# Start-up order of the first projections: weight turns on the vector engine, high halves on the scalar engine, and the waits in front of the first matmuls

A Trainium2 kernel in raw Bass, reviewed for correctness before it was run.

## The reference

~~~python
import numpy as np
import jax
import jax.numpy as jnp
def _softmax(x, axis=-1):
    return jax.nn.softmax(x, axis=axis)
def _gelu(x):
    return jax.nn.gelu(x, approximate=True)
def _silu(x):
    return jax.nn.silu(x)
def _sigmoid(x):
    return jax.nn.sigmoid(x)
def _layernorm(x, axis=-1, eps=1e-05):
    m = jnp.mean(x, axis=axis, keepdims=True)
    v = jnp.var(x, axis=axis, keepdims=True)
    return (x - m) / jnp.sqrt(v + eps)
def _scatter_add(tgt, idx, src, axis=0):
    return tgt.at[idx].add(src)
def _segment_sum(src, seg, n):
    return jax.ops.segment_sum(src, seg, n)
kernel_name = 'mk_decoder_postln_d1_seqx_r4_81af96'
def setup_inputs(seed: int=0):
    np.random.seed(seed)
    _w = jnp.asarray
    def _rec_inputs():
        import jax
        import jax.numpy as jnp
        _rk = jax.random.key(seed)
        x = 7.22e-05 + 1 * jax.random.normal(jax.random.fold_in(_rk, 1), (4, 512, 512), jnp.float32)
        _lenS = 512 - jax.random.randint(jax.random.fold_in(_rk, 7), (4,), 0, max(1, 512 // 4) + 1, jnp.int32)
        _lenS2 = 512 - jax.random.randint(jax.random.fold_in(_rk, 8), (4,), 0, max(1, 512 // 4) + 1, jnp.int32)
        _ctx_2048P = jax.random.normal(jax.random.fold_in(_rk, 11), (4, 16, 512), jnp.float32)
        _ctx_2048c = jax.random.dirichlet(jax.random.fold_in(_rk, 511), 0.3 * jnp.ones((16,), jnp.float32), (4, 512))
        _ctx_2048t = jnp.einsum('bsk,bkd->bsd', _ctx_2048c, _ctx_2048P)
        _ctx_2048t = _ctx_2048t * jax.lax.rsqrt(jnp.mean(jnp.square(_ctx_2048t)) + 1e-12) * 0.953939
        ctx_2048 = 4.13588e-05 + 0.999923 * (_ctx_2048t + 0.3 * jax.random.normal(jax.random.fold_in(_rk, 611), (4, 512, 512), jnp.float32))
        return (x, ctx_2048)
    x, ctx_2048 = _rec_inputs()
    def _L0_attn_setup():
        import jax, jax.numpy as jnp
        import numpy as np
        key = jax.random.key(seed)
        ks = jax.random.split(key, 5)
        B, S, D = (1, 1024, 512)
        H, Dh = (16, 128)
        scale = 1.0 / np.sqrt(D).astype(np.float32)
        return {'x': jax.random.normal(ks[0], (B, S, D), dtype=jnp.float32), 'W_K': jax.random.normal(ks[1], (H, Dh, D), dtype=jnp.float32) * scale, 'W_Q': jax.random.normal(ks[2], (H, Dh, D), dtype=jnp.float32) * scale, 'W_V': jax.random.normal(ks[3], (H, Dh, D), dtype=jnp.float32) * scale, 'W_O': jax.random.normal(ks[4], (D, H * Dh), dtype=jnp.float32) * scale}
    _L0_attn_all = _L0_attn_setup()
    _L0_attn_in = {k: v for k, v in _L0_attn_all.items() if k in ('W_K', 'W_Q', 'W_V', 'W_O')}
    del _L0_attn_all
    def _L0_xattn_setup():
        import jax, jax.numpy as jnp
        import numpy as np
        N_HEAD = 8
        key = jax.random.key(seed)
        k1, k2, k3 = jax.random.split(key, 3)
        B, D, L = (4, 256, 512)
        q = jax.random.normal(k1, (B, D, L), dtype=jnp.float32)
        k = jax.random.normal(k2, (B, D, L), dtype=jnp.float32)
        v = jax.random.normal(k3, (B, D, L), dtype=jnp.float32)
        gamma = jnp.ones((), dtype=jnp.float32)
        return {'q': q, 'k': k, 'v': v, 'gamma': gamma}
    _L0_xattn_all = _L0_xattn_setup()
    _L0_xattn_in = {k: v for k, v in _L0_xattn_all.items() if k in ('gamma',)}
    del _L0_xattn_all
    def _L0_ffn_setup():
        import jax, jax.numpy as jnp
        import numpy as np
        EPS = 1e-08
        def rms_norm(x, eps=EPS):
            mean = jnp.mean(x, axis=-1, keepdims=True)
            var = jnp.var(x, axis=-1, keepdims=True)
            return (x - mean) / jnp.sqrt(var + eps)
        def activation_quant(x):
            s = 127.0 / jnp.max(jnp.abs(x), axis=-1, keepdims=True)
            return jnp.clip(jnp.round(s * x), -128, 127) / s
        def ternary_matmul(x, w):
            return jnp.matmul(x, jnp.sign(w).T)
        key = jax.random.key(seed)
        k0, k1, k2, k3 = jax.random.split(key, 4)
        B, S, D, H = (4, 512, 512, 2048)
        x = jax.random.normal(k0, (B, S, D), dtype=jnp.float32)
        W_g = jax.random.normal(k1, (H, D), dtype=jnp.float32) * 0.01
        W_u = jax.random.normal(k2, (H, D), dtype=jnp.float32) * 0.01
        W_d = jax.random.normal(k3, (D, H), dtype=jnp.float32) * 0.01
        return {'x': x, 'W_g': W_g, 'W_u': W_u, 'W_d': W_d}
    _L0_ffn_all = _L0_ffn_setup()
    _L0_ffn_in = {k: v for k, v in _L0_ffn_all.items() if k in ('W_g', 'W_u', 'W_d')}
    del _L0_ffn_all
    return {'x': x, 'ctx_2048': ctx_2048, 'L0_attn_W_K': _L0_attn_in['W_K'], 'L0_attn_W_Q': _L0_attn_in['W_Q'], 'L0_attn_W_V': _L0_attn_in['W_V'], 'L0_attn_W_O': _L0_attn_in['W_O'], 'L0_xattn_gamma': _L0_xattn_in['gamma'], 'L0_ffn_W_g': _L0_ffn_in['W_g'], 'L0_ffn_W_u': _L0_ffn_in['W_u'], 'L0_ffn_W_d': _L0_ffn_in['W_d']}
def reference(x, ctx_2048, L0_attn_W_K, L0_attn_W_Q, L0_attn_W_V, L0_attn_W_O, L0_xattn_gamma, L0_ffn_W_g, L0_ffn_W_u, L0_ffn_W_d):
    import jax
    import jax.numpy as jnp
    def _L0_attn_ref(x, W_K, W_Q, W_V, W_O):
        import jax, jax.numpy as jnp
        import numpy as np
        b, pos, d_model = x.shape
        d_head = W_K.shape[1]
        k = jnp.einsum('ihd,bpd->biph', W_K, x)
        q = jnp.einsum('ihd,bpd->biph', W_Q, x)
        v = jnp.einsum('ihd,bpd->biph', W_V, x)
        scores = jnp.einsum('biph,biqh->biqp', k, q)
        mask = jnp.tril(jnp.ones((pos, pos), dtype=x.dtype))
        masked = scores * mask - jnp.float32(10000000000.0) * (1.0 - mask)
        attn = jax.nn.softmax(masked / jnp.sqrt(jnp.float32(d_head)), axis=-1)
        z = jnp.einsum('biqp,biph->biqh', attn, v)
        z_flat = jnp.transpose(z, (0, 2, 1, 3)).reshape(b, pos, -1)
        out = jnp.einsum('df,bqf->bqd', W_O, z_flat)
        return out
    def _L0_xattn_ref(q, k, v, gamma):
        import jax, jax.numpy as jnp
        import numpy as np
        N_HEAD = 8
        B, Dq, Lq = q.shape
        Dv, Lk = (v.shape[-2], v.shape[-1])
        h = N_HEAD
        dq = Dq // h
        dv = Dv // h
        qh = q.reshape(B, h, dq, Lq)
        kh = k.reshape(B, h, dq, Lk)
        vh = v.reshape(B, h, dv, Lk)
        scale = 1.0 / jnp.sqrt(jnp.asarray(dq, dtype=q.dtype))
        qk = jnp.einsum('bhdq,bhdl->bhql', qh, kh) * scale
        sm = jax.nn.softmax(qk, axis=-1)
        ret = jnp.einsum('bhql,bhdl->bhdq', sm, vh)
        ret = ret.reshape(B, Dv, Lq)
        return gamma * ret
    def _L0_ffn_ref(x, W_g, W_u, W_d):
        import jax, jax.numpy as jnp
        import numpy as np
        EPS = 1e-08
        def rms_norm(x, eps=EPS):
            mean = jnp.mean(x, axis=-1, keepdims=True)
            var = jnp.var(x, axis=-1, keepdims=True)
            return (x - mean) / jnp.sqrt(var + eps)
        def activation_quant(x):
            s = 127.0 / jnp.max(jnp.abs(x), axis=-1, keepdims=True)
            return jnp.clip(jnp.round(s * x), -128, 127) / s
        def ternary_matmul(x, w):
            return jnp.matmul(x, jnp.sign(w).T)
        xq = activation_quant(rms_norm(x))
        g = jax.nn.silu(ternary_matmul(xq, W_g))
        u = ternary_matmul(xq, W_u)
        p = g * u
        return ternary_matmul(p, W_d)
    x = _layernorm(x + _L0_attn_ref(x, L0_attn_W_K, L0_attn_W_Q, L0_attn_W_V, L0_attn_W_O), axis=-1)
    x = _layernorm(x + _L0_xattn_ref(x, ctx_2048, ctx_2048, L0_xattn_gamma), axis=-1)
    x = _layernorm(x + _L0_ffn_ref(x, L0_ffn_W_g, L0_ffn_W_u, L0_ffn_W_d), axis=-1)
    return x
_drawn_inputs = setup_inputs
def setup_inputs(seed=0):
    import zlib
    import numpy as np
    out = dict(_drawn_inputs(seed))
    spreads = {}
    factors = {}
    for name, (base, spread) in spreads.items():
        noise = np.random.default_rng([zlib.crc32(name.encode()), seed]).standard_normal(out[name].shape)
        drawn = base * np.exp(spread * noise) if base else spread * noise
        out[name] = jnp.asarray(drawn.astype(out[name].dtype))
    for name, factor in factors.items():
        out[name] = (out[name] * factor).astype(out[name].dtype)
    return out
~~~

## The kernel before

This version passed the check below.

Parts that the change does not touch are left out, as marked.

~~~python
import math
from contextlib import ExitStack
from dataclasses import dataclass
import numpy as np
import concourse.bass as bass
from concourse import mybir
F32 = mybir.dt.float32
F32R = mybir.dt.float32r
BF16 = mybir.dt.bfloat16
ALU = mybir.AluOpType
ACT = mybir.ActivationFunctionType
AX = mybir.AxisListType
P = 128
B, S, D = 4, 512, 512
H, DH = 16, 128
XH, XD = 8, 64
HID = 2048
NT = S // P
NC = D // P
NHT = HID // P
SPLIT = ((0, 0), (0, 1), (1, 0))
SCALE = 1.0 / math.sqrt(DH)
XSCALE = 1.0 / math.sqrt(XD)
MASKED = -1.0e10
NORM_APPLY = 7
LN_EPS = 1e-5
FFN_EPS = 1e-8
ROUND = 1.5 * 2.0 ** 23
def chunk_of(x, c):
    return x.rearrange("p (n c) -> p c n", c=NC)[:, c, :]
class Norm:
    def __init__(self, ctx, nc, name):
        sb = lambda n, shape: ctx.enter_context(nc.sbuf_tensor(f"{name}_{n}", shape, F32))
# ... lines 34 to 37 left out
        sem = lambda n: ctx.enter_context(nc.semaphore(f"{name}_{n}"))
# ... lines 39 to 55 left out
class Plan:
    K = 1024
    def __init__(self, ctx, nc, kib):
        self.nc = nc
        self.slab = ctx.enter_context(nc.sbuf_tensor("plan", [P, kib * self.K // 4], F32))
# ... lines 61 to 70 left out
class ContextRows:
    def __init__(self, ctx, nc, context, gamma):
        sb = lambda n, shape: ctx.enter_context(nc.sbuf_tensor(n, shape, F32))
        sem = lambda n: ctx.enter_context(nc.semaphore(n))
        self.context, self.gamma_in = context, gamma
        self.tiles = context.rearrange("b (t p) d -> p (b t) d", p=P)
        self.kept = nc.dram_tensor("context_halves", (B, S, 2, D), F32).ap()
# ... lines 78 to 110 left out
class Signs:
    def __init__(self, ctx, nc):
        sem = lambda n: ctx.enter_context(nc.semaphore(n))
        self.gu = [nc.dram_tensor(f"sign_{n}_kept", (P, NC, HID), BF16).ap() for n in ("g", "u")]
        self.d = nc.dram_tensor("sign_d_kept", (P, NHT * D), F32).ap()
# ... lines 116 to 118 left out
    def load_part(self, sp, n):
        c, half = n // 2, slice(n % 2 * HID // 2, (n % 2 + 1) * HID // 2)
        for out, x in ((self.gT, self.gu[0]), (self.uT, self.gu[1])):
            sp.dma_start(out[:, c, half], x[:, c, half]).then_inc(self.loaded, 16)
def norm_stats(nc, dve, k, norm, tiles, eps, n, first=False):
    if not first:
        wait_apart(dve, k, norm.done, n)
# ... lines 126 to 129 left out
def norm_var(nc, dve, k, norm, eps, n):
# ... lines 131 to 135 left out
    nc.vector.tensor_scalar(norm.var[:], norm.mv[:, :, 1], eps, None, ALU.add).then_inc(norm.var_ready, 1)
def norm_apply(nc, dve, norm, tiles, outs, n, each=False):
    dve.wait_ge(norm.rstd_ready, n + 1)
    for t, x in enumerate(tiles):
        last = nc.vector.tensor_scalar(outs[t], x, norm.mv[:, t, 0:1], norm.rstd[:, t:t + 1],
                                       ALU.subtract, ALU.mult)
        if each or t == NT - 1:
            last.then_inc(norm.done, 1)
def norm_beside(nc, dve, k, norm, tiles, outs, eps, n, u, first=False):
    if u == 0 and not first:
        dve.wait_ge(norm.done, n)
# ... lines 147 to 164 left out
def attention(nc, ctx, plan, banks, x_in, wk, wq, wv, wo, wg, wu, wd, acc, signs, rows, k, norm, cross):
    x_v = x_in.rearrange("b (t p) d -> p (b t) d", p=P)
    E, R = 4, 32
    AHEAD = 3
    ITEMS = H * B
    BEGIN = ["x0", "x1", "x2", "x3", "k0", "x4", "x5", "q0", "x6", "x7", "v0", "s0",
# ... lines 171 to 173 left out
    NPAIR = P * NT * (NT + 1) // 2
    NPROB = NT * (NT + 1) // 2
    PCOLS, VCOLS = NPROB * R, NT * R
    SLAB = PCOLS + VCOLS
    p_at = [sum(NT - u for u in range(j)) for j in range(NT)]
    TURNS = ((0, 0, 1), (1, 0, 2), (2, 0, 2), (2, 2, 1), (3, 0, 2), (3, 2, 2))
    sb = lambda n, shape, dt=F32: ctx.enter_context(nc.sbuf_tensor(n, shape, dt))
    sem = lambda n: ctx.enter_context(nc.semaphore(n))
    halves_of = lambda n, kib, step, shape: [plan.at(f"{n}_{p}", kib + step * i, shape, F32R) for i, p in enumerate(("hi", "lo"))]
    raw = dict(zip(("wk", "wq", "wv", "wo"), rows.nat))
    xT = halves_of("xT", 0, 32, [P, NC, B * S])
    wT = {n: halves_of(f"{n}T", kib, 2, [P, D]) for n, kib in (("wk", 64), ("wq", 68), ("wv", 72), ("wo", 84))}
    w_turned = {n: plan.at(f"{n}_turned", 76 + 2 * i, [P, D]) for i, n in enumerate(raw)}
    kT = halves_of("kT", 88, 2, [P, S])
# ... lines 188 to 202 left out
    scratch = [nc.dram_tensor(f"turned_scratch{i}", (P, E, SLAB), F32).ap() for i in range(2)]
    k_bank, q_bank, v_bank, z_bank = banks[0:4]
    s_bank = banks[4:8]
    FIRST = ITEMS - B
    Z_BANK = (z_bank, k_bank, z_bank, k_bank)
    X_BANK = {t: s_bank[t] if t < NT else (z_bank, s_bank[0], z_bank, s_bank[1])[t % NT] for t in range(B * NT)}
    x_loaded = [sem(f"x_loaded{t}") for t in range(B * NT)]
    w_loaded = {n: sem(f"{n}_loaded") for n in raw}
    w_turn = {n: sem(f"{n}_turn_done") for n in raw}
    w_hi = {n: sem(f"{n}_hi") for n in raw}
    w_lo = {n: sem(f"{n}_lo") for n in raw}
    f_loaded = {n: sem(f"{n}_loaded") for n in ("wg", "wu", "wd")}
    f_turn, signed, signs_kept = sem("ffn_turned"), sem("ffn_signed"), signs.kept
    xt_full, xt_hi, xt_lo = sem("xt_full"), sem("xt_hi"), sem("xt_lo")
    k_full, k_hi, k_lo = sem("k_full"), sem("k_hi"), sem("k_lo")
    q_full, q_hi, q_lo = sem("q_full"), sem("q_hi"), sem("q_lo")
# ... lines 219 to 248 left out
    def sync(sp):
        def exchange(i, par, loads=None, landing=0):
# ... lines 251 to 255 left out
            if landing:
                sp.wait_ge(w_lo["wo"], H)
            elif not isinstance(i, int):
                sp.wait_ge(p_lo, i)
# ... lines 260 to 273 left out
        for t in range(2 * NT, B * NT):
            load_x(t)
        for name, w in (("wk", wk), ("wq", wq), ("wv", wv)):
            sp.wait_ge(w_turn[name], 1)
            load_projection(sp, name, w, 1)
# ... lines 279 to 282 left out
        def keep_signs(h, m):
            wait_apart(sp, k, signed, h * 3 + (m + 2))
            if m < 2:
                sp.dma_start(signs.gu[m][:, :, bass.ds(h * P, P)], sign_gu[m][:]).then_inc(signs_kept, 16)
            else:
                sp.dma_start(signs.d[:, bass.ds(h * D, D)], sign_d[:]).then_inc(signs_kept, 16)
        def loads(h, b, more):
            if not more:
                for name in {1: ("wk", "wq"), 2: ("wv",), 3: ("wo",)}.get(b, ()) if h < H - 1 else ():
                    sp.wait_ge(w_turn[name], H)
                    rows.load_tile(sp, 0, tuple(raw).index(name))
# ... lines 294 to 299 left out
            if b == 1 and more:
                wait_apart(sp, k, w_turn["wq"], h + 2)
                load_projection(sp, "wk", wk, h + 2)
                load_projection(sp, "wq", wq, h + 2)
            if b == 2:
# ... lines 305 to 325 left out
        for b in range(B):
            step(H - 2, b, False)
        loads(H - 1, 0, False)
        exchange(FIRST + 2, 0, lambda: loads(H - 1, 1, False), landing=1)
        loads(H - 1, 2, False)
        exchange(FIRST + 3, 1)
        keep_signs(H - 1, 0)
# ... lines 333 to 341 left out
        rows.keep_halves(sp, halves, k, H - 1)
        sp.wait_ge(o_added, H * B * NT)
    def by_chunk(x):
        return x.rearrange("p (a c s) -> p c a s", a=E, c=NC)
    def weight_views(name, part):
        tmp = w_turned[name][:]
        out = wT[name][part][:]
        if name == "wo":
            return tmp, out
        return by_chunk(tmp), out.rearrange("p (c a s) -> p c a s", c=NC, a=E)
    def gpsimd(pool):
        def weight_lo(name, n):
            pool.wait_ge(w_hi[name], n)
            tmp, out = weight_views(name, 1)
            hi = weight_views(name, 0)[1]
            nc.gpsimd.tensor_tensor(out, tmp, hi.bitcast(F32), ALU.subtract).then_inc(w_lo[name], 1)
        def halves_lo(i, par, landing=0):
            pool.wait_ge(pv_hi, i * 2 + 1)
            nc.gpsimd.tensor_tensor(v[par][1][:], landed_values(landing), v[par][0][:].bitcast(F32), ALU.subtract).then_inc(v_lo, 1)
            pool.wait_ge(pv_hi, i * 2 + 2)
            nc.gpsimd.tensor_tensor(pT[par][1][:], landed_probs(landing), pT[par][0][:].bitcast(F32), ALU.subtract).then_inc(p_lo, 1)
        make_constants(nc, pool, k)
        for name in ("wk", "wq", "wv"):
            weight_lo(name, 1)
        halves_lo(0, 0)
        def step(h, b):
            if b == 0:
                weight_lo("wk", h + 2)
                weight_lo("wo", h + 1)
            if b == 1:
                weight_lo("wv", h + 2)
            halves_lo(h * B + b + 1, (b + 1) % 2)
            if b == 0:
                weight_lo("wq", h + 2)
            if b == 3:
                rows.split(nc, pool, halves, k, h)
        with pool.Fori(0, H - 1) as h:
            for b in range(B):
                step(h, b)
        weight_lo("wo", H)
        halves_lo(FIRST + 1, 1)
        pool.wait_ge(v_full, ITEMS)
        cross.clear_values(pool)
        halves_lo(FIRST + 2, 0, 1)
        norm_gpsimd(nc, pool, norm, k.minus_half, 0)
        halves_lo(FIRST + 3, 1)
        rows.split(nc, pool, halves, k, H - 1)
        pool.wait_ge(rows.split_done, H + 1)
        cross.begin_gpsimd(pool)
    def tensor(pe):
        def project(name, b, bank, full):
            w = wT[name]
            n = 0
            for wp, xp in SPLIT:
                for c in range(NC):
                    n += 1
                    last = nc.tensor.matmul(bank[:], w[wp][:, c * P:(c + 1) * P], xT[xp][:, c, b * S:(b + 1) * S],
                                            start=(n == 1), stop=(n == 3 * NC))
            last.then_inc(full, 1)
        def scores():
            for t in range(NT):
                for n, (qp, kp) in enumerate(SPLIT):
                    last = nc.tensor.matmul(s_bank[t][:, 0:(t + 1) * P], qT[qp][:, t * P:(t + 1) * P],
                                            kT[kp][:, 0:(t + 1) * P], start=(n == 0), stop=(n == 2))
                last.then_inc(scores_full, 1)
        def values_product(i, b, bank):
            if not isinstance(i, int):
                pe.wait_ge(z_lo, i + 1)
            elif i > FIRST + 1:
                pe.wait_ge(z_lo, i)
            else:
                pe.wait_ge(z_lo, FIRST + 1)
            pe.wait_ge(v_lo, i + 1)
            pe.wait_ge(p_lo, i + 1)
            n = 0
            for j in range(NT):
                for vp, pp in SPLIT:
                    n += 1
                    last_mm = nc.tensor.matmul(bank[:, j * P:S].rearrange("p (t a s) -> p t a s", a=E, s=R),
                                               v[b % 2][vp][:, j].rearrange("p a s -> p (a s)"),
                                               pT[b % 2][pp][:].rearrange("p a (n s) -> p n a s", s=R)[:, p_at[j]:p_at[j] + NT - j],
                                               start=(n == 1), stop=(n == 3 * NT))
            last_mm.then_inc(z_full, 1)
        def output_product(i, second=0):
            pe.wait_ge(z_lo, i + 2)
            for t in range(NT):
                if isinstance(i, int) and i > FIRST:
                    pe.wait_ge(o_added, (i - 1) * NT + (t + 1))
                for n, (zp, wp) in enumerate(SPLIT):
                    last_mm = nc.tensor.matmul(s_bank[t][:], zT[second][zp][:, t * P:(t + 1) * P], wT["wo"][wp][:],
                                               start=(n == 0), stop=(n == 2))
                last_mm.then_inc(o_full, 1)
        pe.wait_ge(k.ready, 1)
        for name in BEGIN:
            what, n = name[0], int(name[1:])
            if what == "x":
                pe.wait_ge(x_loaded[n], 16)
                if n in (5, 7):
                    pe.wait_ge(xt_lo, (n + 1) // 3)
                elif n > NT and n % 2 == 0:
                    pe.wait_ge(xt_lo, n - 1)
                elif n > 2 * NT:
                    pe.wait_ge(logits_ready, (n // NT - 1) * NT)
                for c in range(NC):
                    last = nc.tensor.transpose(X_BANK[n][:, c * P:(c + 1) * P], chunk_of(acc[:, n, :], c), k.ident[:])
                last.then_inc(xt_full, 1)
            elif what == "s":
                pe.wait_ge(q_lo, n + 1)
                pe.wait_ge(xt_lo, (n + 2) * NT)
                scores()
            else:
                full, free, bank = {"k": (k_full, k_lo, k_bank), "q": (q_full, q_lo, q_bank), "v": (v_full, v_turn, v_bank)}[what]
                if n == 0:
                    pe.wait_ge(w_lo["w" + what], 1)
                else:
                    pe.wait_ge(free, n)
                pe.wait_ge(xt_lo, (n + 1) * NT)
                project("w" + what, n, bank, full)
        def step(h, b):
            i = h * B + b
            nb = (b + AHEAD) % B
            new = nb == 0
            pe.wait_ge(k_lo, i + AHEAD)
            if new:
                pe.wait_ge(w_lo["wk"], h + 2)
            project("wk", nb, k_bank, k_full)
            values_product(i, b, z_bank)
            pe.wait_ge(q_lo, i + AHEAD)
            if new:
                pe.wait_ge(w_lo["wq"], h + 2)
            project("wq", nb, q_bank, q_full)
            if b == 0:
                pe.wait_ge(w_lo["wo"], h + 1)
            pe.wait_ge(logits_ready, i * NT + AHEAD * NT)
            output_product(i)
            pe.wait_ge(v_turn, i + AHEAD)
            if new:
                pe.wait_ge(w_lo["wv"], h + 2)
            project("wv", nb, v_bank, v_full)
            pe.wait_ge(k_lo, i + AHEAD + 1)
            pe.wait_ge(q_lo, i + AHEAD + 1)
            pe.wait_ge(o_added, i * NT + NT)
            scores()
        with pe.Fori(0, H - 1) as h:
            for b in range(B):
                step(h, b)
        pe.wait_ge(k_lo, ITEMS - 1)
        project("wk", B - 1, k_bank, k_full)
        pe.wait_ge(q_lo, ITEMS - 1)
        project("wq", B - 1, q_bank, q_full)
        pe.wait_ge(v_turn, ITEMS - 1)
        project("wv", B - 1, v_bank, v_full)
        pe.wait_ge(k_lo, ITEMS)
        pe.wait_ge(q_lo, ITEMS)
        pe.wait_ge(o_added, FIRST * NT)
        scores()
        pe.wait_ge(w_lo["wo"], H)
        values_product(FIRST, 0, Z_BANK[0])
        values_product(FIRST + 1, 1, Z_BANK[1])
        pe.wait_ge(logits_ready, ITEMS * NT)
        output_product(FIRST, 0)
        output_product(FIRST + 1, 1)
        pe.wait_ge(v_turn, ITEMS)
        values_product(FIRST + 2, 2, Z_BANK[2])
        for pair in range(2):
            cross.transpose_values(pe, pair)
        output_product(FIRST + 2, 0)
        for pair in range(2, 4):
            cross.transpose_values(pe, pair)
        values_product(FIRST + 3, 3, Z_BANK[3])
        for unit in range(3):
            cross.scores(pe, unit)
        output_product(FIRST + 3, 1)
        for unit in range(3, 8):
            cross.scores(pe, unit)
        pe.wait_ge(o_added, H * B * NT)
        cross.begin_tensor(pe)
    def scalar(act):
        def hi(out, bank, done):
            nc.scalar.copy(out, bank[:]).then_inc(done, 1)
        def weight_hi(name, n):
            act.wait_ge(w_turn[name], n)
            tmp, out = weight_views(name, 0)
            nc.scalar.copy(out, tmp).then_inc(w_hi[name], 1)
        def exps(i, par):
            for t in range(NT):
                cols = slice(s_at[t], s_at[t] + (t + 1) * P)
                act.wait_ge(logits_ready, i * NT + (t + 1))
                nc.scalar.activation(probs[:, cols], probs[:, cols], ACT.Exp, bias=low[:, par, t:t + 1], scale=-1.0,
                                     accum_out=total[:, par, t:t + 1]).then_inc(exp_done, 1)
        def halves_hi(i, par, landing=0):
            act.wait_ge(landed, i * (16 * E) + 16 * E)
            nc.scalar.copy(v[par][0][:], landed_values(landing)).then_inc(pv_hi, 1)
            nc.scalar.copy(pT[par][0][:], landed_probs(landing)).then_inc(pv_hi, 1)
        def sign(h, m):
            act.wait_ge(f_turn, h * 3 + (m + 2))
            act.wait_ge(signs_kept, h * 48 + 1)
            if m < 2:
                out, x = sign_gu[m][:].rearrange("p c (a s) -> p c a s", a=E), by_chunk(f_turned[:])
            else:
                out, x = sign_d[:], f_turned[:]
            nc.scalar.activation(out, x, ACT.Sign).then_inc(signed, 1)
        load_projection(act, "wk", wk, 0)
        act.wait_ge(k.cleared, 1)
        nc.scalar.copy(k.unused[:, 15:16], k.ones[:, 0:1])
        load_projection(act, "wq", wq, 0)
        for name in BEGIN:
            what, n = name[0], int(name[1:])
            if what == "x":
                if n == 2:
                    weight_hi("wk", 1)
                act.wait_ge(xt_full, n + 1)
                nc.scalar.copy(xT[0][:, :, n * P:(n + 1) * P],
                               X_BANK[n][:].rearrange("p (c n) -> p c n", n=P)).then_inc(xt_hi, 1)
                if n == 3:
                    weight_hi("wq", 1)
                if n == 4:
                    weight_hi("wv", 1)
            elif what == "k":
                act.wait_ge(k_full, n + 1)
                hi(kT[0][:], k_bank, k_hi)
            elif what == "q":
                act.wait_ge(q_full, n + 1)
                hi(qT[0][:], q_bank, q_hi)
            elif what == "s" and n < 2:
                exps(n, n)
                if n == 1:
                    halves_hi(0, 0)
        def step(h, b):
            i = h * B + b
            exps(i + 2, (b + 2) % B)
            act.wait_ge(k_full, i + AHEAD + 1)
            hi(kT[0][:], k_bank, k_hi)
            if b == 0:
                weight_hi("wk", h + 2)
                weight_hi("wo", h + 1)
            if b == 1:
                weight_hi("wv", h + 2)
            if b >= 2:
                sign(h, b - 2)
            act.wait_ge(z_full, i + 1)
            hi(zT[0][0][:], z_bank, z_hi)
            halves_hi(i + 1, (b + 1) % 2)
            act.wait_ge(q_full, i + AHEAD + 1)
            hi(qT[0][:], q_bank, q_hi)
            if b == 0:
                weight_hi("wq", h + 2)
            if b == 3:
                sign(h, 2)
        with act.Fori(0, H - 1) as h:
            for b in range(B):
                step(h, b)
        def z_hi_of(b):
            act.wait_ge(z_full, FIRST + b + 1)
            hi(zT[b % 2][0][:], Z_BANK[b], z_hi)
        exps(FIRST + 2, 2)
        act.wait_ge(k_full, ITEMS)
        hi(kT[0][:], k_bank, k_hi)
        weight_hi("wo", H)
        halves_hi(FIRST + 1, 1)
        act.wait_ge(q_full, ITEMS)
        hi(qT[0][:], q_bank, q_hi)
        sign(H - 1, 0)
        exps(FIRST + 3, 3)
        z_hi_of(0)
        halves_hi(FIRST + 2, 0, 1)
# ... lines 608 to 615 left out
        for pair in range(2, 4):
            cross.values_hi(act, pair)
        z_hi_of(3)
        cross.begin_scalar(act)
    def vector(dve):
        def lo(parts, bank, hi_done, n, done):
            dve.wait_ge(hi_done, n)
            nc.vector.tensor_tensor(parts[1][:], bank[:], parts[0][:].bitcast(F32), ALU.subtract).then_inc(done, 1)
        def turn_views(out, x, chunked):
            if not chunked:
                return out, x
            return out.rearrange("p (a c s) -> p a c s", a=E, c=NC), x.rearrange("p (a r c) -> p a c r", a=E, c=NC)
        def turn_weight(name, n):
            if not isinstance(n, int) or n > 1:
                dve.wait_ge(w_lo[name], n - 1)
            dve.wait_ge(w_loaded[name], n * (16 * E))
            nc.vector.transpose(*turn_views(w_turned[name][:], raw[name][:], name != "wo")).then_inc(w_turn[name], 1)
        def turn_ffn(name, h, m):
            dve.wait_ge(signed, h * 3 + m + 1)
            dve.wait_ge(f_loaded[name], h * (16 * E) + 16 * E)
            nc.vector.transpose(*turn_views(f_turned[:], raw_ffn[:, m % 2, :], m < 2)).then_inc(f_turn, 1)
        def rows_of_scores(i, par):
            for t in range(NT):
                wait_apart(dve, k, scores_full, i * NT + (t + 1))
                n = (t + 1) * P
                nc.vector.tensor_tensor_reduce(
                    out=probs[:, s_at[t]:s_at[t] + n], in0=s_bank[t][:, 0:n],
                    in1=k.mask[:, S - n:S], scale=-SCALE, scalar=3.0e38, op0=ALU.add, op1=ALU.min,
                    accum_out=low[:, par, t:t + 1]).then_inc(logits_ready, 1)
        def turn_probs(i, par):
            for t, j, n in TURNS:
                dve.wait_ge(exp_done, i * NT + (t + 1))
                at = s_at[t] + j * P
                first = p_at[j] + t - j
                step = p_at[j + 1] - 1 - p_at[j] if n == 2 else 1
                last = nc.vector.transpose(
                    turned[:, :, 0:PCOLS].rearrange("p c (n s) -> p n c s", s=R)[:, first:first + step * (n - 1) + 1:step],
                    probs[:, at:at + n * P].rearrange("p (n c r) -> p n c r", c=E, r=R))
            last.then_inc(p_turn, 1)
        def turn_v(i, par):
            dve.wait_ge(v_full, i + 1)
            if not isinstance(i, int) or i > 0:
                dve.wait_ge(written, i * 16)
            nc.vector.transpose(turned[:, :, PCOLS:SLAB].rearrange("p c (j s) -> p j c s", j=NT),
                                v_bank[:].rearrange("p (j c r) -> p j c r", c=E, r=R)).then_inc(v_turn, 1)
        dve.wait_ge(k.ready, 1)
        start_at_one(nc, k, z_lo, signed, signs_kept, f_turn, rows.split_done)
        for name in BEGIN:
            what, n = name[0], int(name[1:])
            if what == "x":
                if n == 1:
                    turn_weight("wk", 1)
                if n == 3:
                    turn_weight("wq", 1)
                if n == 4:
                    turn_weight("wv", 1)
                if n == 8:
                    turn_weight("wo", 1)
                dve.wait_ge(xt_hi, n + 1)
                cols = slice(n * P, (n + 1) * P)
                nc.vector.tensor_tensor(xT[1][:, :, cols], X_BANK[n][:].rearrange("p (c n) -> p c n", n=P),
                                        xT[0][:, :, cols].bitcast(F32), ALU.subtract).then_inc(xt_lo, 1)
            elif what == "k":
                lo(kT, k_bank, k_hi, n + 1, k_lo)
            elif what == "q":
                if n > 0:
                    turn_probs(n - 1, (n - 1) % 2)
                lo(qT, q_bank, q_hi, n + 1, q_lo)
            elif what == "v":
                turn_v(n, n % 2)
            elif what == "s":
                rows_of_scores(n, n)
        def add_outputs(i, b):
            dve.wait_ge(exp_done, i * NT + NT)
            nc.vector.reciprocal(recip[:, b, :], total[:, b, :]).then_inc(recip_ready, 1)
            dve.wait_ge(recip_ready, i + 1)
            for t in range(NT):
                dve.wait_ge(o_full, i * NT + (t + 1))
                nc.vector.scalar_tensor_tensor(out=acc[:, b * NT + t, :], in0=s_bank[t][:], scalar=recip[:, b, t:t + 1],
                                               in1=acc[:, b * NT + t, :], op0=ALU.mult, op1=ALU.add).then_inc(o_added, 1)
        def step(h, b):
            i = h * B + b
            if b < 3:
                turn_weight(("wk", "wv", "wo")[b], h + 2)
            turn_probs(i + 2, b % 2)
            lo(kT, k_bank, k_hi, i + AHEAD + 1, k_lo)
            lo(zT[0], z_bank, z_hi, i + 1, z_lo)
            if b == 0:
                turn_weight("wq", h + 2)
            if b == 3:
                turn_ffn("wd", h, 2)
            lo(qT, q_bank, q_hi, i + AHEAD + 1, q_lo)
            add_outputs(i, b)
            if b in (1, 2):
                turn_ffn(("wg", "wu")[b - 1], h, b - 1)
            turn_v(i + AHEAD, (b + 1) % 2)
            rows_of_scores(i + AHEAD, (b + AHEAD) % B)
        with dve.Fori(0, H - 1) as h:
            for b in range(B):
                step(h, b)
        def z_lo_of(b):
            lo(zT[b % 2], Z_BANK[b], z_hi, FIRST + b + 1, z_lo)
        turn_probs(FIRST + 2, 0)
        lo(kT, k_bank, k_hi, ITEMS, k_lo)
        lo(qT, q_bank, q_hi, ITEMS, q_lo)
# ... lines 721 to 764 left out
def cross_attention(nc, ctx, plan, bank, acc, source, norm1, quant, signs, k):
    S_AHEAD, PT_AHEAD = 10, NT - 2
    NORM1_STATS, NORM1_VAR = (17, 21, 25, 29), 30
    nat, nat_loaded = source.nat, source.nat_loaded
    ITEMS, UNITS = B * XH, B * XH * NT
    PAIRS = XH // 2
    sb = lambda n, shape, dt=F32: ctx.enter_context(nc.sbuf_tensor(n, shape, dt))
    sem = lambda n: ctx.enter_context(nc.semaphore(n))
# ... lines 773 to 781 left out
    recip = sb("xprob_recip", [P, 4, NT])
    z_bank, score_bank, pt_bank = [bank[0], bank[3]], bank[1:3], bank[4:8]
    zeroed, applied = sem("x_zeroed"), sem("norm1_applied")
    first_applied, first_hi, first_lo = sem("norm1_first"), sem("xn_first_hi"), sem("xn_first_lo")
# ... lines 786 to 792 left out
    BEGIN_BANKS = (bank[1], bank[2], bank[3], bank[0])
    def bank_of(v):
        return BEGIN_BANKS[v % 4] if v < S_AHEAD else score_bank[v % 2]
    def ahead(b, h, d):
        return b + (h + d) // XH, (h + d) % XH
    N2_UNITS = NORM_APPLY + NT
    NQ_UNITS = 2 * N2_UNITS
    AMAX_UNITS = NQ_UNITS + NT
# ... lines 801 to 806 left out
    def value_bank(b, pair):
        return score_bank[pair % 2] if b < 0 else pt_bank[NT - 1]
    def is_item(b, h, *item):
        return (b, h) == item
# ... lines 811 to 902 left out
    def scores_tile(pe, b, h, t, v):
# ... lines 904 to 907 left out
        if t == 0:
            pe.wait_ge(source.halves_loaded[h % 2], b * (32 * PAIRS) + 32 * (h // 2 + 1))
            if v < 2 * NT:
                pe.wait_ge(first_lo, h + 1)
            else:
                pe.wait_ge(xs_loaded[h % 2], b * (32 * PAIRS) + 32 * (h // 2))
        for p in range(2):
# ... lines 915 to 1125 left out
class Quantiser:
    def __init__(self, ctx, nc, plan, acc, k, norm2, norm_q):
        sb = lambda n, shape, dt=F32: ctx.enter_context(nc.sbuf_tensor(n, shape, dt))
        sem = lambda n: ctx.enter_context(nc.semaphore(n))
# ... lines 1130 to 1190 left out
def ffn(nc, plan, bank, acc, signs, out, quant, k, norm3):
    out_v = out.rearrange("b (t p) d -> p (b t) d", p=P)
    gT, uT = signs.gT, signs.uT
    with ExitStack() as ctx:
        sb = lambda n, shape, dt=F32: ctx.enter_context(nc.sbuf_tensor(n, shape, dt))
        sem = lambda n: ctx.enter_context(nc.semaphore(n))
# ... lines 1197 to 1203 left out
        pT = [[plan.at(f"prod{i}_{p}", 50 + 4 * i + 2 * n, [P, S], F32R) for n, p in enumerate(("hi", "lo"))] for i in range(2)]
        g_bank, u_bank, y_bank = bank[0:2], bank[2:4], bank[4:8]
        wd_loaded = [sem(f"wd_loaded{t}") for t in range(0, NHT, 4)]
        row_ready, xqt_ready = sem("row_ready"), sem("xqt_ready")
# ... lines 1208 to 1212 left out
        X_BANKS = (g_bank[0], u_bank[0])
# ... lines 1214 to 1217 left out
        with nc.Block() as block:
# ... lines 1219 to 1230 left out
            def _(pool):
# ... lines 1232 to 1235 left out
                def batch(b, first, last):
                    for t in range(NHT):
# ... lines 1238 to 1242 left out
                        if t == NQ_STATS - 1 and not last:
                            norm_gpsimd(nc, pool, norm_q, k.minus_half, b + 1)
                batch(0, True, False)
                with pool.Fori(1, B - 1) as b:
                    batch(b, False, False)
                batch(B - 1, False, True)
                norm_gpsimd(nc, pool, norm3, k.minus_half, B - 1)
            @block.tensor
            def _(pe):
                def turn_x(b, first):
# ... lines 1253 to 1255 left out
                    for c in range(NC):
                        bank = X_BANKS[c // 2][:].bitcast(BF16)
                        for t in range(NT):
                            at = c % 2 * S + t * P
                            last = nc.tensor.transpose(bank[:, at:at + P], chunk_of(xq[:, t, :], c), k.ident16[:])
                        if c % 2 == 1:
                            last.then_inc(xqt_full, 1)
# ... lines 1263 to 1268 left out
                def gate_up(b, t):
                    i = t % 2
                    if t >= 2:
                        pe.wait_ge(prod_ready, b * NHT + (t - 1))
                    for w, bank in ((gT, g_bank[i]), (uT, u_bank[i])):
                        for c in range(NC):
                            last = nc.tensor.matmul(bank[:], w[:, c, t * P:(t + 1) * P], xqT[:, c, :], start=(c == 0), stop=(c == NC - 1))
                    last.then_inc(gu_full, 1)
                def down(b, t, first):
# ... lines 1278 to 1294 left out
                def batch(b, first, last):
# ... lines 1296 to 1299 left out
                    for t in range(NHT):
                        if t + 2 < NHT:
                            gate_up(b, t + 2)
                        if t == NHT - 2 and not last:
                            turn_x(b + 1, False)
                        down(b, t, first)
                        if t == NHT - 2 and not last:
                            spread_steps(b + 1)
                batch(0, True, False)
                with pe.Fori(1, B - 1) as b:
                    batch(b, False, False)
                batch(B - 1, False, True)
            @block.scalar
            def _(act):
# ... lines 1314 to 1329 left out
                def batch(b, first, last):
# ... lines 1331 to 1335 left out
                    if not last:
                        keep_xqT(b + 1)
                        keep_steps(b + 1)
                batch(0, True, False)
                with act.Fori(1, B - 1) as b:
                    batch(b, False, False)
                batch(B - 1, False, True)
            @block.vector
            def _(dve):
# ... lines 1345 to 1356 left out
                def batch(b, first, last):
# ... lines 1358 to 1362 left out
                    for t in range(NHT):
# ... lines 1364 to 1371 left out
                        if not last:
                            if t == N2_STATS:
                                quant.norm_2_stats(dve, b + 1, False)
                            if t == N2_APPLY:
                                quant.norm_2_apply(dve, b + 1)
                            if t == NQ_STATS:
                                quant.norm_q_stats(dve, b + 1, False)
                            if t == NQ_APPLY:
                                quant.norm_q_apply(dve, b + 1, False)
                            if t == LEVELS:
                                quant.row_amax(dve, b + 1)
                                quant.levels(dve, b + 1)
                            if t == SCALED:
                                quant.scale_up(dve, b + 1, False)
                            if t == QUANTISE:
                                quant.quantise(dve, b + 1, False)
                            if t == SPREAD:
                                quant.spread_out(dve, b + 1, False)
                        product(b, t)
                    tiles = tiles_of(b)
                    dve.wait_ge(step_kept, b + 1)
                    for t in range(NT):
# ... lines 1394 to 1396 left out
                        if last and t >= 1:
                            dve.wait_ge(y_added, b * NT + (t + 1))
                            nc.vector.bn_stats(norm3.stats[:, t - 1, :], tiles[t - 1])
                batch(0, True, False)
                with dve.Fori(1, B - 1) as b:
                    batch(b, False, False)
                batch(B - 1, False, True)
                tiles = tiles_of(B - 1)
                dve.wait_ge(y_added, B * NT + 1)
# ... lines 1406 to 1408 left out
class Constants:
    def __init__(self, ctx, nc):
        sb = lambda n, shape, dt=F32: ctx.enter_context(nc.sbuf_tensor(n, shape, dt))
# ... lines 1412 to 1419 left out
        self.cleared = ctx.enter_context(nc.semaphore("consts_cleared"))
        self.ready = ctx.enter_context(nc.semaphore("consts_ready"))
# ... lines 1422 to 1432 left out
def decoder_layer(nc, x, context, wk, wq, wv, wo, gamma, wg, wu, wd, out):
    with ExitStack() as ctx:
        acc = ctx.enter_context(nc.sbuf_tensor("acc", [P, B * NT, D], F32))
# ... lines 1436 to 1442 left out
        bank = [ctx.enter_context(nc.psum_tensor(f"bank{i}", [P, 512], F32)) for i in range(8)]
        cross, begin = cross_attention(nc, ctx, plan, bank, acc, rows, norms[0], quant, signs, k)
        self_attention = attention(nc, ctx, plan, bank, x, wk, wq, wv, wo, wg, wu, wd, acc, signs, rows, k, norms[0], begin)
        with nc.Block() as block:
            @block.sync
# ... lines 1448 to 1463 left out
            def _(dve):
                self_attention.vector(dve)
                cross.vector(dve)
        ffn(nc, plan, bank, acc, signs, out, quant, k, norms[3])
_INS = ["x", "ctx_2048", "L0_attn_W_K", "L0_attn_W_Q", "L0_attn_W_V", "L0_attn_W_O", "L0_xattn_gamma",
        "L0_ffn_W_g", "L0_ffn_W_u", "L0_ffn_W_d"]
def kernel(**inputs):
    import concourse.bacc as _bacc
    from concourse.bass_utils import run_bass_kernel_spmd as _run
    nc = _bacc.Bacc("TRN2", target_bir_lowering=False, num_devices=1)
    arrays, args = {}, []
    for name in _INS:
# ... lines 1476 to 1479 left out
        args.append(nc.dram_tensor(f"in_{name}_dram", a.shape, mybir.dt.from_np(a.dtype), kind="ExternalInput").ap())
    out = nc.dram_tensor("out_dram", (B, S, D), F32, kind="ExternalOutput").ap()
# ... lines 1482 to 1485 left out
~~~

## The change

The change shortens the start of the attention phase. The first K, Q and V projections no longer wait for every high and low half up front. `project` takes a `first` flag and waits before each of the three split products only for the halves that product reads. The weight turns on the vector engine and the `wk` high half on the scalar engine move later, so that the first x tiles pass through both engines without weight work in between.

~~~diff
--- before.py
+++ after.py
@@ -388,12 +388,15 @@
         rows.split(nc, pool, halves, k, H - 1)
         pool.wait_ge(rows.split_done, H + 1)
         cross.begin_gpsimd(pool)
     def tensor(pe):
-        def project(name, b, bank, full):
+        def project(name, b, bank, full, first=False):
             w = wT[name]
             n = 0
             for wp, xp in SPLIT:
+                if first:
+                    pe.wait_ge((w_lo if wp else w_hi)[name], 1)
+                    pe.wait_ge(xt_lo if xp else xt_hi, NT)
                 for c in range(NC):
                     n += 1
                     last = nc.tensor.matmul(bank[:], w[wp][:, c * P:(c + 1) * P], xT[xp][:, c, b * S:(b + 1) * S],
                                             start=(n == 1), stop=(n == 3 * NC))
@@ -450,14 +453,12 @@
                 pe.wait_ge(xt_lo, (n + 2) * NT)
                 scores()
             else:
                 full, free, bank = {"k": (k_full, k_lo, k_bank), "q": (q_full, q_lo, q_bank), "v": (v_full, v_turn, v_bank)}[what]
-                if n == 0:
-                    pe.wait_ge(w_lo["w" + what], 1)
-                else:
+                if n > 0:
                     pe.wait_ge(free, n)
-                pe.wait_ge(xt_lo, (n + 1) * NT)
-                project("w" + what, n, bank, full)
+                    pe.wait_ge(xt_lo, (n + 1) * NT)
+                project("w" + what, n, bank, full, n == 0)
         def step(h, b):
             i = h * B + b
             nb = (b + AHEAD) % B
             new = nb == 0
@@ -547,14 +548,13 @@
         load_projection(act, "wq", wq, 0)
         for name in BEGIN:
             what, n = name[0], int(name[1:])
             if what == "x":
-                if n == 2:
-                    weight_hi("wk", 1)
                 act.wait_ge(xt_full, n + 1)
                 nc.scalar.copy(xT[0][:, :, n * P:(n + 1) * P],
                                X_BANK[n][:].rearrange("p (c n) -> p c n", n=P)).then_inc(xt_hi, 1)
                 if n == 3:
+                    weight_hi("wk", 1)
                     weight_hi("wq", 1)
                 if n == 4:
                     weight_hi("wv", 1)
             elif what == "k":
@@ -662,13 +662,12 @@
         start_at_one(nc, k, z_lo, signed, signs_kept, f_turn, rows.split_done)
         for name in BEGIN:
             what, n = name[0], int(name[1:])
             if what == "x":
-                if n == 1:
+                if n == 2:
                     turn_weight("wk", 1)
-                if n == 3:
+                if n == 4:
                     turn_weight("wq", 1)
-                if n == 4:
                     turn_weight("wv", 1)
                 if n == 8:
                     turn_weight("wo", 1)
                 dve.wait_ge(xt_hi, n + 1)
~~~

## The check

The check is the build for the chip, then a run in the instruction-level simulator with its race detector on. The run must end, and the outputs must be finite and agree with the reference within bounds. The ways it can end:

A. it passes
B. a data race: two accesses to the same memory (SBUF, PSUM or DRAM) that nothing orders, a PSUM bank conflict among them
C. a semaphore race: a wait that different increments can meet, or an increment or clear that is not ordered with a wait and can change what the wait sees
D. deadlock or hang: instructions wait on each other for ever, whether the build finds the cycle, the simulator stops, or the run times out
E. NaN or inf turns up in an output or on the way
F. wrong values: finite, but they differ from the reference by more than the check allows
G. a read of memory that was never written or still holds another tile's data, or an access out of bounds
H. the build refuses the kernel: no space, an operand or instruction that the hardware rules do not allow, or a check of the builder such as low-precision accumulation
I. the chip stops the program with an error

## The review, before the run

The start-up runs from one list that the tensor engine, ScalarE and VectorE each walk in their own program order: `"x0", "x1", "x2", "x3", "k0", "x4", "x5", "q0", ...`. The change moves work between list positions on two engines, so cross-engine order is the main risk.

**Tensor engine, finer waits.**
- For `n == 0`, the (0,0) product waits `w_hi >= 1` and `xt_hi >= NT`. The (0,1) product adds `xt_lo >= 4`, and the (1,0) product adds `w_lo >= 1`.
- Each operand that `project` reads, `w[wp]` and `xT[xp][:, c, 0:S]`, is covered by the matching semaphore. The four x tiles of batch 0 are exactly `NT` increments.
- The three products stay one accumulation group in one bank, with `start` at n=1 and `stop` at n=12. Waits between the matmuls do not disturb it.
- `k_bank` is `banks[0]`. Tiles x0 to x3 go to `s_bank`, so nothing else is in `k_bank` at k0.
- For `n > 0` the old waits `free >= n` and `xt_lo >= (n+1)*NT` remain.

**x tiles.** ScalarE copies after `xt_full >= n+1`, and VectorE subtracts after `xt_hi >= n+1`. The PE reuse guards, such as `xt_lo >= 2` before x5 lands in `s_bank[0]`, are unchanged. No new bank conflict is visible.

**Weight buffers.** `w_turned` and `wT` are still ordered by `w_turn`, then `w_hi`, then `w_lo`. The first `turn_weight(name, 1)` waits only for `w_loaded >= 64`, and those loads depend on nothing that moved. Shapes, dtypes and arithmetic are untouched.

**wk order.** VectorE runs x0 lo, x1 lo, turn wk, x2 lo, x3 lo. ScalarE runs the high copies of x0 to x3, then `weight_hi("wk", 1)`. VectorE needs only `xt_hi >= 2` before turning wk, so `w_turn["wk"]` arrives. GpSimd makes `w_lo["wk"]`, and the tensor engine finishes k0 and raises `k_full` to 1.

**wq order, the place to trust least.**
- ScalarE at x3 runs `weight_hi("wq", 1)` directly after wk. It opens with `act.wait_ge(w_turn[name], n)`, which here is `w_turn["wq"] >= 1`.
- The only instruction that raises this semaphore is the VectorE transpose in `turn_weight("wq", 1)`. `start_at_one` does not list it.
- That call used to run before the x3 subtract. It now sits under `if n == 4`, at list entry x4.
- Between x3 and x4 the list holds `k0`. VectorE there executes `lo(kT, k_bank, k_hi, n + 1, k_lo)`, whose first line is `dve.wait_ge(hi_done, n)`, which means `k_hi >= 1`.
- `k_hi` first rises in ScalarE's k0 entry, `hi(kT[0][:], k_bank, k_hi)`. That comes after `weight_hi("wq", 1)` in ScalarE's stream.

The cycle is closed. ScalarE at x3 waits for the wq turn, which VectorE issues at x4. VectorE at k0 waits for `k_hi`, which ScalarE issues at k0, behind the wait it is stuck on. Both values stay at 0, and both streams are in order, so no timing opens the cycle.

The other engines then pile up. The tensor engine transposes x4 and x5 and stops in q0's first product on `w_hi["wq"] >= 1`. GpSimd stops in `weight_lo("wq", 1)` on the same semaphore. SyncE stops on `w_turn["wq"] >= 1` before reloading wq.

In the earlier version wq was turned before the x3 subtract, ahead of VectorE's k0 wait, so no cycle existed. wv would be safe: ScalarE asks for it after x4, and VectorE would turn it at x4 without needing x4's high half.

The accesses that execute before the stall are ordered as above, so a race report first is unlikely. No output is written before the stall, so wrong values cannot come first.

Chances: A 2%, B 1%, C 1%, D 94%, E 0.5%, F 0.5%, G 0.5%, H 0.5%, I 0%.

Forecast: D.

## The result

The version deadlocked.

~~~text
DeadlockException: Deadlock detected!
simulate(): machine quiescent with 31 timeline(s) still parked — deadlock:
  core 0 I-1263: parked on SemWait { wait: SyncWait { sync_type: semaphore, id: 193, ant_name: Some("wq_hi"), wait_mode: sem_ge_imm, wait_value: Some(1), wait_reg: None }, receive_overhead_ns: 12 }
  core 0 I-141: parked on SemWait { wait: SyncWait { sync_type: semaphore, id: 189, ant_name: Some("wq_turn_done"), wait_mode: sem_ge_imm, wait_value: Some(1), wait_reg: None }, receive_overhead_ns: 0 }
  core 0 I-3707: parked on SemWait { wait: SyncWait { sync_type: semaphore, id: 189, ant_name: Some("wq_turn_done"), wait_mode: sem_ge_imm, wait_value: Some(1), wait_reg: None }, receive_overhead_ns: 8 }
  core 0 I-3709: parked on DeviceAcquire { device: Engine { engine: Activation, component: WAIT_STAGE }, role: OTHER, parts: DeviceParts { mask: 65535, mode: 0 } }
  core 0 I-3711: parked on DeviceAcquire { device: Engine { engine: Activation, component: WAIT_STAGE }, role: OTHER, parts: DeviceParts { mask: 65535, mode: 0 } }
  core 0 I-3713: parked on DeviceAcquire { device: Engine { engine: Activation, component: WAIT_STAGE }, role: OTHER, parts: DeviceParts { mask: 65535, mode: 0 } }
  core 0 I-3715: parked on DeviceAcquire { device: Engine { engine: Activation, component: WAIT_STAGE }, role: OTHER, parts: DeviceParts { mask: 65535, mode: 0 } }
  core 0 I-3717: parked on DeviceAcquire { device: Engine { engine: Activation, component: WAIT_STAGE }, role: OTHER, parts: DeviceParts { mask: 65535, mode: 0 } }
  core 0 I-3719: parked on DeviceAcquire { device: Engine { engine: Activation, component: WAIT_STAGE }, role: OTHER, parts: DeviceParts { mask: 65535, mode: 0 } }
  core 0 I-3721: parked on DeviceAcquire { device: Engine { engine: Activation, component: WAIT_STAGE }, role: OTHER, parts: DeviceParts { mask: 65535, mode: 0 } }
  core 0 I-3723: parked on DeviceAcquire { device: Engine { engine: Activation, component: WAIT_STAGE }, role: OTHER, parts: DeviceParts { mask: 65535, mode: 0 } }
  core 0 I-3727: parked on DeviceAcquire { device: Engine { engine: Activation, component: ISSUE_QUEUE }, role: OTHER, parts: DeviceParts { mask: 65535, mode: 0 } }
  core 0 I-3727: parked on DeviceAcquire { device: Engine { engine: Activation, component: SEQ }, role: OTHER, parts: DeviceParts { mask: 65535, mode: 0 } }
  core 0 I-4663: parked on SemWait { wait: SyncWait { sync_type: semaphore, id: 209, ant_name: Some("k_hi"), wait_mode: sem_ge_imm, wait_value: Some(1), wait_reg: None }, receive_overhead_ns: 7 }
[cut]
~~~

## The repair

A later version passed the same check. Against the failing version:

~~~diff
--- before.py
+++ after.py
@@ -660,26 +660,27 @@
                                 v_bank[:].rearrange("p (j c r) -> p j c r", c=E, r=R)).then_inc(v_turn, 1)
         dve.wait_ge(k.ready, 1)
         start_at_one(nc, k, z_lo, signed, signs_kept, f_turn, rows.split_done)
         for name in BEGIN:
             what, n = name[0], int(name[1:])
             if what == "x":
                 if n == 2:
                     turn_weight("wk", 1)
                 if n == 4:
-                    turn_weight("wq", 1)
                     turn_weight("wv", 1)
                 if n == 8:
                     turn_weight("wo", 1)
                 dve.wait_ge(xt_hi, n + 1)
                 cols = slice(n * P, (n + 1) * P)
                 nc.vector.tensor_tensor(xT[1][:, :, cols], X_BANK[n][:].rearrange("p (c n) -> p c n", n=P),
                                         xT[0][:, :, cols].bitcast(F32), ALU.subtract).then_inc(xt_lo, 1)
+                if n == 3:
+                    turn_weight("wq", 1)
             elif what == "k":
                 lo(kT, k_bank, k_hi, n + 1, k_lo)
             elif what == "q":
                 if n > 0:
                     turn_probs(n - 1, (n - 1) % 2)
                 lo(qT, q_bank, q_hi, n + 1, q_lo)
             elif what == "v":
                 turn_v(n, n % 2)
             elif what == "s":
~~~

## Which parts matter

Each of these was run through the same check:

- only the part of the repair at lines 669 to 669 (from `turn_weight("wq", 1)`) of the failing version: deadlocked, as before
- only the part of the repair at lines 677 to 677 (from `elif what == "k":`) of the failing version: failed with a data race ("RaceCondition: Single-core race (core 0) / WRITE(wq_turned_79) without proper synchronization with prior op READ(wq_turned_79) which is Pool instruction #15, but this WRITE is only synchronized with Pool instructions through #14. / Prior Instruction I-792 :  PL TensorTensor wait:S[wq_hi]>=1 out=[dt.float32r@wqT_lo_73_set:[[512, 128], [1, 512]]] in=[dt.float32@wq_turned_79_set:[[512, 128], [32, 4], [128, 4], [1, 32]], dt.float32@wqT_hi_72_set:[[512, 128], [1, 512]]] op=AluOpType.subtract  update:S[wq_lo]++1")

## Why

The fault is a cycle of two waits between ScalarE and VectorE in the start-up list. The list begins `"x0", "x1", "x2", "x3", "k0", "x4", ...`, and each of the two engines walks it in its own program order.

**Places in code order.**
- ScalarE, entry x3: after the copy that raises `xt_hi` to 4, it runs `weight_hi("wk", 1)` and then `weight_hi("wq", 1)`. The latter begins with `act.wait_ge(w_turn[name], n)`, here `wq_turn_done >= 1`.
- ScalarE, entry k0, which comes later: `hi(kT[0][:], k_bank, k_hi)`. This is the first increment of `k_hi`.
- VectorE, entry k0: `lo(kT, k_bank, k_hi, n + 1, k_lo)`, which begins with `dve.wait_ge(hi_done, n)`, here `k_hi >= 1`.
- VectorE, entry x4, which comes later: `turn_weight("wq", 1)`. This is the first increment of `wq_turn_done`.

ScalarE at x3 waits for what VectorE issues at x4. VectorE cannot reach x4, because at k0 it waits for what ScalarE issues at k0, behind the x3 wait. Both semaphores stay at 0. In the earlier version the wq turn stood under `if n == 3`, ahead of VectorE's k0 wait, so there was no cycle.

**The message.** I-3707 is parked on `wq_turn_done` at 1. I-3709 to I-3723 are parked on the Activation `WAIT_STAGE`. Together these fit ScalarE's `weight_hi("wq", 1)` with its successors queued behind it. I-4663, parked on `k_hi` at 1, fits VectorE at k0.

I-141 also waits for `wq_turn_done`. Of the printed code, only SyncE's `sp.wait_ge(w_turn[name], 1)` fits it. I-1263 waits for `wq_hi`, as both the tensor engine at q0 and GpSimd in `weight_lo("wq", 1)` would. These are victims of the cycle and not part of it.

**The repair.** It moves the wq turn to the end of VectorE's x3 entry, after the x3 subtract. That subtract needs `xt_hi >= 4`, which ScalarE raises before it enters `weight_hi`. VectorE therefore reaches the turn, ScalarE passes `weight_hi("wq", 1)` and raises `k_hi` at k0, and VectorE passes k0. The cycle is removed, not hidden from the check.

**Both halves of the move are needed, as the runs of parts show.**
- Deleting only the x4 call deadlocks as before. No first wq turn is left in the start-up, and the next one is the loop's `turn_weight("wq", h + 2)`.
- Adding only the x3 call ends in a data race, and the GpSimd instruction it names waits for `wq_hi >= 1`, a value the deadlocked version never reaches. The x4 call then turns wq a second time. With `n` equal to 1, `turn_weight` skips `dve.wait_ge(w_lo[name], n - 1)`. The second write of `wq_turned` is thus unordered with GpSimd's read in `weight_lo`, which the message names.

The split waits in `project`, the later wk turn, the later `weight_hi("wk", 1)` and the wv turn at x4 have nothing to do with the fault. The repaired version keeps all of them and passes.

**Not settled.** The message is cut and does not name the engine of every parked instruction. Moving ScalarE's `weight_hi("wq", 1)` directly behind its k0 entry should also break the cycle (not run).

## On a chip

A chip would hang too: each of two in-order engines would wait for an increment that stands behind the other's wait. This rests on the code and on the Trainium skill: the page "TensorE: Matmul & The Clock Gate" calls the ScalarE and VectorE queues strict FIFO, and "Debugging Trainium Hangs" lists unsatisfiable semaphore waits as a cause of hangs, which end in an execution timeout. No chip run is shown.

## The review in hindsight

The review named the fault and the letter. The deciding step was to place VectorE's `k0` entry between x3 and x4: "Between x3 and x4 the list holds `k0`." From there it took the first line of each helper, `act.wait_ge(w_turn[name], n)` and `dve.wait_ge(hi_done, n)`, and asked where in the other engine's stream the matching increment stands.

It also asked whether `start_at_one` could supply the missing count and found that it does not. Its list of engines that pile up agrees with the parked waits on `wq_hi` and `wq_turn_done`, and the wait on `k_hi` is the other side of its cycle. It rightly cleared wv, whose turn stayed at x4 in the repair.

One statement is too strong but harmless. It says that the only instruction raising `w_turn["wq"]` is the transpose in `turn_weight("wq", 1)`. The loop's `turn_weight("wq", h + 2)` raises it as well, but stands later in VectorE's stream and cannot help here.

## What to carry to other kernels

When work moves along a list that several in-order engines walk, find for each moved producer every wait it now stands behind, and for each consumer what increments stand behind the consumer's own wait. One shift past an entry where the two engines already hand data over can close a cycle, even though each semaphore's total count is still right. When a producer is moved, delete the old call as well: here a second call wrote the buffer again without the reuse wait, and the run showed a race.
